# A change to a kernel

A Trainium2 kernel in raw Bass. Each change is traced through the code before it is run; then its result is given, and at the end why.

## The inputs

The reference program's inputs, by name, type and shape:

~~~text
L0_attn_x: float32 [4, 512, 512]
L0_attn_qkv: float32 [512, 1536]
L0_attn_o_proj: float32 [512, 512]
L0_attn_gamma: float32 [512]
L0_attn_beta: float32 [512]
L0_ffn_W1: float32 [2048, 512]
L0_ffn_W2: float32 [512, 2048]
L0_ffn_W3: float32 [2048, 512]
L1_attn_B: float32 [256, 512]
L1_attn_C: float32 [512, 256]
L1_attn_D: float32 [512]
L1_ffn_gate_w: float32 [1408, 512]
L1_ffn_up_w: float32 [1408, 512]
L1_ffn_down_w: float32 [512, 1408]
L1_ffn_gate_s: float32 [1408]
L1_ffn_up_s: float32 [1408]
L1_ffn_down_s: float32 [512]
~~~

## The kernel

This version passes the check below. Parts that the changes do not touch are left out, as marked.

~~~python
from contextlib import ExitStack
import numpy as np
import concourse.bass as bass
import concourse.mybir as mybir
from concourse.alu_op_type import AluOpType as ALU
F32 = mybir.dt.float32
F32R = mybir.dt.float32r
I32 = mybir.dt.int32
MAX = bass.bass_isa.ReduceOp.max
ACT = mybir.ActivationFunctionType
AX = mybir.AxisListType
P = 128
D = 512
KD = D // P
CH = 4
TOK = 512
TT = TOK // P
PT = 2 * TT
# ... lines 19 to 24 left out
KIB = 1024
UNITS = {"A": HA // P, "B": HB // P}
# ... lines 27 to 30 left out
W13_BASE = {"A": 0, "B": UNITS["A"], "S": UNITS["A"] + UNITS["B"]}
W2_BASE = {"A": 0, "B": BLOCKS["A"], "S": BLOCKS["A"] + BLOCKS["B"]}
PASSES = [("A", 0, 0), ("A", 0, 1), ("A", 2, 0), ("A", 2, 1), ("B", 3, 0), ("B", 3, 1), ("B", 5, 0), ("B", 5, 1)]
BEFORE_T, BEFORE_B, BEFORE_S = 2, 4, 6
# ... lines 35 to 37 left out
BX, BY, BZ, BW, BV, RING = 0, 1, 2, 3, 4, 5
# ... lines 39 to 41 left out
TWICE_IN, TURNED_EARLY = (12, 13, 14, 15), (13, 14, 15)
# ... lines 43 to 45 left out
LATE = {4: {}, 5: {0: (5, 6, 7)}, 6: {0: (1, 2), 1: (3,)}, 7: {0: (5, 6, 7)}}
FINISH = {4: {}, 5: {1: (0, 1), 2: (2, 3), 3: (4,), 4: (5, 6, 7)}, 6: {}, 7: {1: (0, 1), 2: (2, 3), 3: (4, 5, 6, 7)}}
STATS = {4: {0: (0, 1), 1: (2, 3), 2: (4, 5), 3: (6, 7)}, 5: {3: (0, 1, 2, 3), 4: (4, 5), 5: (None, None, 6, 7)},
# ... lines 49 to 53 left out
SWAPPED = (0, 2, 3)
BLOCK = 32
LANDED = 16 * 4
FIRST_CONVERSION = {5: 6, 6: 5, 7: 6}
TURNS = {4: (4, 5, 6, 7), 5: (5, 6, 7, 8), 6: (4, 5, 6, 7), 7: ()}
AHEAD = (0, 1, 2)
class Pass:
    def __init__(self, no, kind, li, pair, u0, v0, w2_0):
        self.no, self.kind, self.li, self.pair = no, kind, li, pair
        self.u0, self.v0, self.n, self.w2_0 = u0, v0, UNITS[kind], w2_0
# ... lines 64 to 67 left out
        self.turn_slots = TURNS.get(no, tuple(range(self.offset + 4, self.offset + 4 + PT // 2)))
        self.downs = [[] for _ in range(self.n + 1)]
        self.turns = [[] for _ in range(self.n + 1)]
class Plan:
    def __init__(self):
        self.passes, self.bank, self.free_by, self.user = [], {}, {}, {}
        self.lo_no, self.hid_set, self.w2_slot_free, self.before = {}, {}, {}, {}
        self.u = self.w2 = self.d = self.lo = self.uses = 0
        self.own, self.other, self.spare = [], [], 2
        self.turn = self.norm = PT
        self.norm_base = {}
        for no in range(len(PASSES)):
# ... lines 80 to 87 left out
        self.bank[key] = b = RING + 3 - banks + self.uses % banks
# ... lines 89 to 91 left out
    def add_pass(self, no):
        kind, li, pair = PASSES[no]
        ps = Pass(no, kind, li, pair, self.u, self.u + (no >= BEFORE_S), self.w2)
        self.passes.append(ps)
        if no not in (BEFORE_T - 1, len(PASSES) - 1):
            self.norm_base[no] = self.norm
            self.norm += PT
        tiles = {s: [] for s in range(ps.n + 1)}
# ... lines 100 to 104 left out
        for s in range(ps.n + 1):
            for g, i in tiles[s]:
                self.before[self.d] = newest.get(i)
                newest[i] = self.d
                if s == ps.n and kind == "B" and i < len(END_BANKS):
                    self.bank["d", self.d] = END_BANKS[i]
                    self.user[END_BANKS[i]] = ("d", self.d)
                    ps.downs[s].append((g, i, self.d))
                    self.d += 1
                else:
                    self.down(ps.downs[s], g, i, 3)
# ... lines 116 to 128 stand in the diff
                    self.turn += 1
        if kind == "B":
# ... lines 131 to 164 left out
        for what, c, tiles in STATE_ORDER:
# ... lines 166 to 182 left out
def build(nc, t):
    plan = Plan()
    passes = plan.passes
    w2_raw = nc.dram_tensor("w2_scratch", [HA // P, P, D], F32).ap()
    w13_kept = nc.dram_tensor("w13_kept", [W13_BASE["S"] + 1, P, 2 * 7 * 2 * P], F32).ap()
# ... lines 188 to 193 stand in the diff
        def sem(name):
            return ctx.enter_context(nc.semaphore(name))
# ... lines 196 to 203 left out
        def at(name, shape, dt, region, offset=0):
            return nc.alloc_sbuf_tensor_at(name, shape, dt, offset=where[region] + offset)
# ... lines 206 to 208 left out
        xs = at("xs", [P, 5, 2, TOK], F32, "xs")
        w13 = at("w13", [P, 2, 2, 14 * P], F32R, "w13")
        w2 = at("w2", [P, 4, 2, D], F32R, "w2")
        hid = at("hid", [P, 5, 2, TOK], F32R, "hid")
        hid_more = [at(f"hid_more{i}", [P, 2, TOK], F32R, "xs", (8 + 4 * i) * KIB) for i in range(2)]
        sg = at("sg", [P, 3, TOK], F32, "sg")
        xn = at("xn", [P, 4, D], F32, "xn")
# ... lines 216 to 225 left out
        LAST_W2 = W2_BASE["S"] + 1
# ... lines 227 to 229 left out
        q_hi = at("q_hi", [P, KD, TOK], F32R, "xc", 32 * KIB)
        q_lo = at("q_lo", [P, KD, TOK], F32R, "xc", 40 * KIB)
        v_hi = at("v_hi", [P, KD, D], F32R, "w2")
        v_lo = at("v_lo", [P, KD, D], F32R, "w2", 8 * KIB)
# ... lines 234 to 239 stand in the diff
        att_hi = [at(f"att_hi{i}", [P, KD, D], F32R, *att_at[i]) for i in range(4)]
        att_lo = [at(f"att_lo{i}", [P, KD, D], F32R, att_at[i][0], att_at[i][1] + 8 * KIB) for i in range(4)]
        fw_hi = [at(f"fw_hi{i}", [P, 4, D], F32R, *((("xc", 32 * KIB), ("w2", 0))[i])) for i in range(2)]
        fw_lo = [at(f"fw_lo{i}", [P, 4, D], F32R, *((("xc", 40 * KIB), ("w2", 8 * KIB))[i])) for i in range(2)]
        fw_tmp = at("fw_tmp", [P, 4, D], F32, "sp", 8 * KIB)
# ... lines 245 to 263 left out
        gamma, beta = small[:, 0:KD], small[:, KD:2 * KD]
# ... lines 265 to 286 left out
        ps_ = ctx.enter_context(nc.psum_tensor("psum", [P, 8, D], F32))
        def bank(b):
            return ps_[:, b, :]
# ... lines 290 to 297 left out
        kept13 = [sem(f"kept13_{i}") for i in range(2)]
        kept2 = [sem(f"kept2_{i}") for i in range(4)]
# ... lines 300 to 320 left out
        y_seeded, z_seeded, w_seeded, p5_kept, c22_ready = (sem("y_seeded"), sem("z_seeded"), sem("w_seeded"),
                                                            sem("p5_kept"), sem("c22_ready"))
        c11_read, c12_read, c21_read, c22_read = sem("c11_read"), sem("c12_read"), sem("c21_read"), sem("c22_read")
# ... lines 324 to 328 left out
        stats_ready, rstd_ready, xn_ready = sem("stats_ready"), sem("rstd_ready"), sem("xn_ready")
        swapped = sem("swapped")
        s_swapped, s_stored, s_in = sem("s_swapped"), sem("s_stored"), sem("s_in")
        turn_ready, turned, sums_ready = sem("turn_ready"), sem("turned"), sem("sums_ready")
        xc_hi_ready, xc_ready = sem("xc_hi_ready"), sem("xc_ready")
        skip_done, term_added = sem("skip_done"), sem("term_added")
        sn_ready, sturn_ready, s_hi_ready, s_ready = (sem("sn_ready"), sem("sturn_ready"), sem("s_hi_ready"),
# ... lines 336 to 343 stand in the diff
        att_done, att_added = sem("att_done"), sem("att_added")
        dve_step, pool_step, table_in = sem("dve_step"), sem("pool_step"), sem("table_in")
        freed = {"d": added, "n": turned, "s": s_ready}
# ... lines 347 to 361 stand in the diff
        for ps in passes[BEFORE_B:]:
# ... lines 363 to 411 left out
        def raw(n, r):
# ... lines 413 to 417 left out
        def w13_source(n):
            part = flat[:, 4:11, :] if odd(n) else flat[:, 1:8, :] if n < W13_BASE["S"] else flat[:, 0:7, :]
# ... lines 420 to 438 left out
        def s_tile(c, i):
            return xn[:, i, :] if c == 2 else y[:, i, :]
        def next_tile(c, i):
            return xn[:, i, :] if c == 0 else y[:, TT + i, :]
        def t_tile(n):
            h, j = n // 2, n % 2
# ... lines 445 to 452 stand in the diff
            if zero != "b":
# ... lines 454 to 462 left out
        def _(sp):
            def w13_part(v, block, cols, landed):
                sp.dma_start(w13[:, v % 2, 0, cols].bitcast(F32), w13_kept[block][:, cols]).then_inc(landed[v % 2], 16)
            def w13_load(v, block, second_before=None, with_low=True, low_before=False):
                if v < 2 * UNITS["A"]:
                    sp.wait_ge(kept13[block % 2], nth(block, 2))
                if block == W13_BASE["B"]:
                    for i in range(2):
                        sp.wait_ge(kept13[i], nth(W13_BASE["S"] - i, 2))
# ... lines 472 to 505 left out
            def flat_load(n):
                first, second = ((t["w1a"][n], t["w3a"][n]) if n < W13_BASE["B"] else (t["b"][0], t["b"][1])
                                 if n == W13_BASE["S"] else (t["gate"][n - W13_BASE["B"]], t["up"][n - W13_BASE["B"]]))
                landed, _ = raw_landed(n)
# ... lines 510 to 571 left out
            def turn_load(ps, k):
                c, cols = k // 2, slice(k % 2 * 2 * P, (k % 2 + 1) * 2 * P)
                sp.wait_ge(swapped, swaps_before(ps) + 2 * k + 2)
                if k:
                    sp.wait_ge(turn_in[ps.no], k * LANDED)
                elif SWAPPED.index(ps.no):
                    sp.wait_ge(*all_turned(SWAPPED[SWAPPED.index(ps.no) - 1] + 1))
                for a in range(P // BLOCK):
                    sp.dma_start(turn_scratch[:, :, :, a, :].rearrange("i b k t -> i (b k) t"),
                                 swap[a * BLOCK:(a + 1) * BLOCK, :, :, :, :].rearrange("p b k j i -> p (b k) (j i)")
                                 ).then_inc(turn_stored[ps.no], 16)
                sp.wait_ge(turn_stored[ps.no], (k + 1) * LANDED)
# ... lines 584 to 589 stand in the diff
                    rows = slice(h * P // BLOCK, (h + 1) * P // BLOCK)
# ... lines 591 to 593 left out
                sp.wait_ge(t_full, filled["v", 2, 1])
# ... lines 595 to 651 left out
            for ps in passes[1:]:
                if ps.no == BEFORE_T:
                    sp.wait_ge(mix_split_kept, 16 * len(MIX_IN))
                    sp.wait_ge(p4_done, T_UNITS)
                    for m in range(2):
                        sp.dma_start(mix_hi[m][:, :, :].rearrange("p k d -> p (k d)").bitcast(F32),
# ... lines 658 to 663 stand in the diff
                    early, late_low = ps.kind == "B" and s < 4, ps.kind == "B" and s in AHEAD
                    if s + 1 < ps.n:
                        w13_load(ps.v0 + s + 1, W13_BASE[ps.kind] + s + 1,
                                 ps.u0 + s - 1 if ps.kind == "B" and s else None, not early,
# ... lines 668 to 681 left out
                    if ps.no in SWAPPED and s in ps.norms:
                        turn_load(ps, ps.norms.index(s))
                    if ps.no == 1:
                        if s == 0:
                            sp.dma_start(half_down_s[:, :], t["down_s"]).then_inc(hds_in, 16)
                        if 1 <= s <= UNITS["B"] + 1:
# ... lines 688 to 694 stand in the diff
            for c in range(2):
                sp.wait_ge(x_final, 2 * PT + (c + 1) * TT)
                sp.dma_start(t["out"][:, c * TT:(c + 1) * TT, :], x[:, c * TT:(c + 1) * TT, :]).then_inc(out_done, 16)
            for i in range(PT):
                by_pool = sum(k <= i for k in FINISHED_BY_POOL)
                if i in FINISHED_BY_POOL:
                    sp.wait_ge(x_ended, by_pool)
                else:
                    sp.wait_ge(x_final, 3 * PT + i + 1 - by_pool)
                sp.dma_start(t["out"][:, PT + i, :], x[:, PT + i, :]).then_inc(out_done, 16)
            sp.wait_ge(out_done, 16 * (2 + PT))
        @block.tensor
        def _(pe):
# ... lines 708 to 742 left out
            def turn(source, b):
                for k in range(KD):
                    last = pe.transpose(ps_[:, b, k * P:(k + 1) * P], source[:, k * P:(k + 1) * P], ident[:, :])
                return last
            def bank_free(kind, n):
                user = plan.free_by[kind, n]
                if user:
                    pe.wait_ge(freed[user[0]], user[1] + 1)
# ... lines 751 to 759 left out
            def rest_wait(ps, s):
                v = ps.v0 + s
                pe.wait_ge(w13_rest_in[v % 2], nth(v - passes[1].v0, 2))
            def weights_wait(ps, s, exact):
# ... lines 764 to 766 left out
                else:
                    pe.wait_ge(w13_in[v % 2], nth(v - passes[1].v0, 2))
                    if ps.kind == "A":
                        rest_wait(ps, s)
                    if not exact:
                        pe.wait_ge(w13_lo_in[v % 2], nth(v - passes[1].v0, 2))
# ... lines 773 to 780 stand in the diff
                    pe.wait_ge(tanh_ready, 2 * CH)
                if after_ternary(ps, s):
                    pe.wait_ge(added, ended_before(ps, END_BANKS.index(BX)))
                if u:
                    pe.wait_ge(c11_read, u)
# ... lines 786 to 788 left out
            def fifth_product(ps, s, exact):
                u = ps.u0 + s
                weights_wait(ps, s, exact)
                if u:
                    pe.wait_ge(p5_kept, u)
# ... lines 794 to 800 left out
                if after_ternary(ps, s):
                    pe.wait_ge(added, ended_before(ps, END_BANKS.index(BV)))
# ... lines 803 to 838 left out
            def group_wait(ps, g):
                for b in ps.groups[g]:
# ... lines 841 to 843 left out
                    else:
                        pe.wait_ge(w2_in[n % 4], nth(n - BLOCKS["A"], 4))
            def down(ps, g, i, d, exact):
                onto = ps.kind == "B" and g == len(ps.groups) - 1
                if onto:
                    pe.wait_ge(seeded, seeds_before(ps) + SEED_ORDER.index(i) + 1)
# ... lines 850 to 854 left out
            def fill(ps, tiles, exact):
                g = len(ps.groups) - 2
                group_wait(ps, g)
                for i in tiles:
                    pe.wait_ge(seeded, seeds_before(ps) + SEED_ORDER.index(i) + 1)
                    last = group(ps, g, i, plan.bank["d", ps.downs[-1][i][2]], False, False, exact,
                                 i == FILL_ORDER[0])
                if tiles[-1] == FILL_ORDER[-1]:
# ... lines 863 to 878 stand in the diff
                        if ps.kind == "B":
                            fill(ps, FILL_ORDER[:1], exact)
                        second_half(ps, s, exact)
                        turn_tiles(ps, s)
                    if ps.no == 0 and s == 2:
# ... lines 884 to 896 stand in the diff
                for g, i, d in ps.downs[ps.n]:
                    down(ps, g, i, d, exact)
            def state_up(c, j):
                b, v, m = 2 * (c % 2) + j, S_UNIT, s_blocks(c).start
                if c < 2:
                    pe.wait_ge(xc_ready, conv_base(BEFORE_S) - 4 + 2 * c + 2)
                    if j == 0:
                        pe.wait_ge(c11_read, S_UNIT)
# ... lines 905 to 908 left out
                        pe.wait_ge(added, ended_before(passes[BEFORE_S], END_BANKS.index(BZ if c else BY)))
# ... lines 910 to 912 left out
                if c == 0 and j == 0:
                    pe.wait_ge(w13_in[v % 2], nth(v - passes[1].v0, 2))
                    pe.wait_ge(w13_rest_in[v % 2], nth(v - passes[1].v0, 2))
                    pe.wait_ge(w13_lo_in[v % 2], nth(v - passes[1].v0, 2))
# ... lines 917 to 958 left out
            def pair_wait(key):
                w = t_use[key]
                if w >= 2:
                    pe.wait_ge(t_free, w - 1)
                return w % 2 * 2
# ... lines 964 to 992 left out
            def attend(c, i):
                if i % 2 == 0:
                    pe.wait_ge(t_free, t_use["v", c, i // 2] + 1)
                pe.wait_ge(p_ready, TT * c + i + 1)
                for k in range(i + 1):
                    ks = slice(k * P, (k + 1) * P)
                    h = p_at(c, i)
# ... lines 1000 to 1015 stand in the diff
                pe.wait_ge(mix_in[0], 32)
# ... lines 1017 to 1019 left out
                for c in range(CH):
                    v_pair(c, 0)
                    pe.wait_ge(t_free, t_use["q", c, 1] + 1)
                    if c == 0:
                        pe.wait_ge(p5_kept, T_UNITS)
# ... lines 1025 to 1034 left out
                            attend(c, i)
                        break
# ... lines 1037 to 1049 stand in the diff
            def start_turns(c):
                for i in range(TT):
                    n = TT * c + i
                    pe.wait_ge(xn_ready, n + 1)
# ... lines 1054 to 1057 left out
                    turn(xn[:, i, :], (BV if c else BX) + i).then_inc(turn_ready, 1)
# ... lines 1059 to 1090 left out
        def _(act):
            copy, AF = nc.scalar.activation, ACT
# ... lines 1093 to 1152 left out
            def w13_split(n):
# ... lines 1154 to 1161 left out
                else:
                    if n == W13_BASE["B"]:
                        act.wait_ge(xc_ready, 14)
                    else:
                        act.wait_ge(kept13[(n - 1) % 2], nth(n - 1, 2))
                    out = prep13[:, 0, :]
                copy(out, w13_source(n), AF.Copy).then_inc(w13_hi_ready, 1)
            def w2_split(n):
                act.wait_ge(w2raw_in[n % 2], nth(n, 2))
                if n < BLOCKS["A"]:
                    if n == 0:
                        act.wait_ge(fw_full, 16)
                    if n >= 4:
                        act.wait_ge(down_ready, plan.w2_slot_free[n] + 1)
                        act.wait_ge(kept2[n % 4], nth(n - 4, 4))
                    out = w2[:, n % 4, 0, :]
                else:
                    if n == LAST_W2:
                        act.wait_ge(w13_ready, W13_BASE["S"] + 1)
                    elif n > BLOCKS["A"]:
                        act.wait_ge(kept2[(n - 1) % 4], nth(n - 1, 4))
                    out = (prep2_last if n == LAST_W2 else prep2)[:, 0, :]
                copy(out, w2_in_raw[:, n % 2, :], AF.Copy).then_inc(w2_hi_ready, 1)
            def low_parts(k):
                act.wait_ge(w13_ready, W13_BASE["B"] + k + 1)
                act.wait_ge(w2_ready, W2_BASE["B"] + k + 1)
                parts = [prep13[:, 1, 0:7 * P], prep13[:, 1, 7 * P:], prep2[:, 1, :]]
                for i, part in enumerate(parts):
                    if k or i:
# ... lines 1191 to 1221 stand in the diff
            def seed_y(u):
                act.wait_ge(p1_done, u + 1)
# ... lines 1224 to 1227 left out
                copy(bank(BY), bank(BX), AF.Copy).then_inc(y_seeded, 1)
            def keep_p5(u, ps=None):
# ... lines 1230 to 1241 left out
                copy(own(u), bank(BV), AF.Copy).then_inc(p5_kept, 1)
# ... lines 1243 to 1280 left out
            def seed_w(u):
# ... lines 1282 to 1286 left out
                copy(bank(BW), bank(BY), AF.Copy).then_inc(w_seeded, 1)
            def silu_c12(ps, s):
# ... lines 1289 to 1292 left out
                if u == S_UNIT:
                    act.wait_ge(skip_done, 2 * PT)
                copy(other(u), bank(BZ), AF.Silu, scale=gate_scale(ps, s)).then_inc(c12_read, 1)
            def up_slot(ps, s):
# ... lines 1297 to 1308 left out
                if u == 0:
                    convert(ps, 5)
                    convert(ps, 6)
# ... lines 1312 to 1325 stand in the diff
                    if s > 1:
                        low_parts(s - 2)
# ... lines 1328 to 1335 stand in the diff
                    if ps.no == 0 and s == ps.norms[0]:
                        act.wait_ge(mix_split_kept, 32)
                    norm_pair(ps, ps.norms.index(s))
# ... lines 1339 to 1344 left out
                    fw_scale(3, 3)
                if ps.no == 1 and s == UNITS["B"] + 1:
# ... lines 1347 to 1373 stand in the diff
                    user, n = plan.free_by["d", d]
                    act.wait_ge(freed[user], n + 1)
                else:
                    reader = {BX: c11_read, BV: p5_kept, BZ: c12_read, BY: c22_ready, BW: c21_read}[plan.bank["d", d]]
                    act.wait_ge(reader, ps.u0 + ps.n)
                act.wait_ge(added, plan.before[d] + 1)
                copy(bank(plan.bank["d", d]), y[:, i, :], AF.Copy).then_inc(seeded, 1)
# ... lines 1381 to 1385 left out
            def ternary_slot(ps, s):
                u, last, ahead = ps.u0 + s, s == ps.n - 1, s in AHEAD
                if after_ternary(ps, s):
                    act.wait_ge(added, ended_before(ps, END_BANKS.index(BY)))
# ... lines 1390 to 1498 left out
            def pair_hi(key, dst):
                w = t_use[key]
                act.wait_ge(t_full, filled[key])
                for i in range(2):
                    copy(dst[:, 2 * key[2] + i, :], bank(w % 2 * 2 + i), AF.Copy).then_inc(att_hi_ready, 1)
            def numerators(c, i):
# ... lines 1505 to 1508 left out
                copy(sg[:, i % 2, 0:n], ps_[:, 4 + i, 0:n], AF.Exp, bias=negmax[:, i:i + 1], scale=SCORE_SCALE,
                     accum_out=rowsum[:, i:i + 1]).then_inc(exp_ready, 1)
            def p_hi(c, i):
                act.wait_ge(p_full, TT * c + i + 1)
                if i >= 2 and c + 1 < CH:
# ... lines 1514 to 1536 stand in the diff
                pair_hi(("q", 0, 1), q_hi)
                for c in range(CH):
# ... lines 1539 to 1554 left out
                    if not more:
                        convert(passes[BEFORE_T], 1)
                        convert(passes[BEFORE_T], 2)
# ... lines 1558 to 1571 stand in the diff
                    if more:
                        pair_hi(("q", c + 1, 1), q_hi)
                    if c == 2:
                        convert(passes[BEFORE_T], 0)
# ... lines 1576 to 1578 left out
            copy(low_max[:, 1:2], minus_half[:, 0:1], AF.Silu).then_inc(table_in, 1)
            act.wait_ge(had_in, 16)
            copy(had, had_raw[:, :], AF.Copy).then_inc(had_ready, 1)
            copy(neg_had, had_raw[:, :], AF.Copy, scale=-1.0).then_inc(had_ready, 1)
# ... lines 1583 to 1634 left out
        def _(pool):
# ... lines 1636 to 1724 left out
            for k in FINISHED_BY_POOL:
                _, i, d = passes[-1].downs[-1][k]
# ... lines 1727 to 1729 left out
        def _(dve):
            tt = nc.vector.tensor_tensor
# ... lines 1732 to 1737 left out
            def norm_stats(tiles=range(TT)):
                c = events[0] % CH
                if tiles[0] == 0 and events[0]:
                    dve.wait_ge(stats_ready, events[0])
                for i in tiles:
                    last = nc.vector.bn_stats(stats[:, i, :], x[:, c * TT + i, :])
                link(last)
                for i in tiles:
                    last = nc.vector.bn_aggr(meanvar[:, c * TT + i, :], stats[:, i, :])
                if tiles[-1] == TT - 1:
                    last.then_inc(stats_ready, 1)
                    events[0] += 1
# ... lines 1750 to 1889 left out
            def gated_second(ps, s):
                u, scale = ps.u0 + s, up_scale(ps, s)
# ... lines 1892 to 1895 left out
            def gated_first(ps, s):
                u, scale = ps.u0 + s, up_scale(ps, s)
                dve.wait_ge(c11_read, u + 1)
# ... lines 1899 to 1904 left out
            def second_stats(h):
                dve.wait_ge(fn_ready, 2 * h + 2)
                if h:
                    dve.wait_ge(stats2_ready, h)
                for j in range(2):
                    last = nc.vector.bn_stats(stats2[:, j, :], first_norm_tile(h, j))
                link(last)
                if h:
                    dve.wait_ge(rstd2_ready, h)
# ... lines 1914 to 1926 stand in the diff
                if u == 0:
# ... lines 1928 to 1933 left out
                elif ps.no == 0 and s + 1 < UNITS["A"]:
# ... lines 1935 to 1944 stand in the diff
                        convert(following, 1)
# ... lines 1946 to 1951 left out
                for k, (g, i, d) in enumerate(ps.downs[s]):
                    add_tile(ps, g, i, d)
                    if k == (TT - 1 if ps.no == 0 else 1):
# ... lines 1955 to 1963 stand in the diff
                    middle(ps, s, at)
# ... lines 1965 to 1975 left out
                if not last:
# ... lines 1977 to 1980 left out
                    if u == 1:
# ... lines 1982 to 1987 stand in the diff
                if ps.no == 0 and s != 1 and s + 2 < UNITS["A"]:
# ... lines 1989 to 2008 left out
            def tail(ps):
                following, m = follower(ps), 4
                tiles = ps.downs[ps.n]
# ... lines 2012 to 2017 left out
            def extra(ps, s, n):
                late, final, tiles = (table[ps.no].get(s, ()) for table in (LATE, FINISH, STATS))
# ... lines 2020 to 2100 left out
            def ternary_end(ps):
                tiles, m = ps.downs[-1], 2
# ... lines 2103 to 2130 left out
            def state_add(c, i):
                _, tile, d = plan.s_downs[c][i]
# ... lines 2133 to 2197 left out
            def pair_lo(key, dst_hi, dst_lo):
# ... lines 2199 to 2203 left out
                last.then_inc(t_free, 1)
# ... lines 2205 to 2212 left out
            def p_lo(c, i):
# ... lines 2214 to 2217 left out
                tt(hid[:, h, 1, 0:n], ps_[:, 4 + i, 0:n], hid[:, h, 0, 0:n], ALU.subtract).then_inc(p_ready, 1)
            def attended(c, i):
                link(nc.vector.reciprocal(rowinv[:, i:i + 1], rowsum[:, i:i + 1]))
                at_x = x[:, c * TT + i, :]
                dve.wait_ge(att_done, TT * c + i + 1)
# ... lines 2223 to 2237 stand in the diff
                    dve.wait_ge(xn_ready, 2 * PT + TT * c + i + 1)
# ... lines 2239 to 2246 stand in the diff
                pair_lo(("q", 0, 1), q_hi, q_lo)
                for c in range(CH):
# ... lines 2249 to 2251 left out
                        maxima(c, i)
                    p_lo(c, 0)
# ... lines 2254 to 2261 stand in the diff
                    pair_lo(("v", c, 1), v_hi, v_lo)
                    if not more:
# ... lines 2264 to 2270 left out
                        convert(passes[BEFORE_T], 5)
                        attended(c, 3)
                        break
# ... lines 2274 to 2287 stand in the diff
                    attended(c, 2)
                    pair_lo(("q", c + 1, 1), q_hi, q_lo)
# ... lines 2290 to 2390 left out
~~~

## The check

Each version is built for the chip and then run in the instruction-level simulator with its race detector on. The run must end, and the outputs must be finite and agree with the reference within bounds. A version can fail by a data race, a semaphore race, a deadlock, NaN or inf, wrong values, a read of memory that it has not written, or a refusal by the build. The simulator fills memory that was never written with NaN and refuses most reads of bytes that still belong to an earlier tile.

## Change 1, to the kernel above

~~~diff
--- before.py
+++ after.py
@@ -116,13 +116,7 @@
                 if i == PT - 1:
                     for b in ps.groups[g]:
                         self.w2_slot_free[self.w2 + b + 4] = self.d - 1
-            if no == BEFORE_T - 1:
-                if s in TURNED_EARLY:
-                    for j, b in enumerate((BV, BX)):
-                        n = 2 * TURNED_EARLY.index(s) + j
-                        self.bank["t", n] = b
-                        ps.turns[s].append((n, n))
-            elif no < len(PASSES) - 1 and no not in SWAPPED and s in ps.turn_slots:
+            if BEFORE_T <= no < len(PASSES) - 1 and no not in SWAPPED and s in ps.turn_slots:
                 for j in range(2):
                     self.use(("n", self.turn), 3)
                     ps.turns[s].append((self.turn, 2 * ps.turn_slots.index(s) + j))
@@ -188,6 +182,7 @@
     w2_kept = nc.dram_tensor("w2_kept", [W2_BASE["S"] + 2, P, 2 * D], F32).ap()
     turn_scratch = nc.dram_tensor("turn_scratch", [BLOCK, P // BLOCK, KD, P // BLOCK, 2 * BLOCK], F32).ap()
     s_scratch = nc.dram_tensor("s_scratch", [2, KD, 2 * P // BLOCK, BLOCK, P // BLOCK, 2 * BLOCK], F32).ap()
+    x_scratch = nc.dram_tensor("x_scratch", [2, KD, P // BLOCK, BLOCK, P // BLOCK, 2 * BLOCK], F32).ap()
     mix_raw = nc.dram_tensor("mix_raw", [2, P, KD * D], F32).ap()
     mix_kept = nc.dram_tensor("mix_kept", [2, P, 2, KD * D], F32).ap()
     with ExitStack() as ctx:
@@ -234,6 +229,8 @@
         xt_hi = [at(f"xt_hi{i}", [P, KD, TOK], F32R, r) for i, r in enumerate(("xs", "sp"))]
         xt_lo = [at(f"xt_lo{i}", [P, KD, TOK], F32R, r, 8 * KIB) for i, r in enumerate(("xs", "sp"))]
         xnb = at("xnb", [P, 4, D], F32, "hid", 8 * KIB)
+        xt_swap = [at(f"xt_swap{i}", [P, KD, P // BLOCK, BLOCK, 2], F32, "xn", 4 * i * KIB) for i in range(2)]
+        xt_raw = [at(f"xt_raw{i}", [P, KD, 2 * P], F32, *((("xs", 16 * KIB), ("hid", 16 * KIB))[i])) for i in range(2)]
         s_swap = at("s_swap", [P, 2, KD, P // BLOCK, BLOCK, 2], F32, "hid", 8 * KIB)
         att_raw = [at(f"att_raw{i}", [P, KD, D], F32, *((("xc", 48 * KIB), ("w13", 16 * KIB))[i])) for i in range(2)]
         att_at = [("xc", 0), ("xc", 16 * KIB), ("w13", 0), ("hid", 0)]
@@ -336,8 +333,8 @@
                                                       sem("s_ready"))
         fn_ready, stats2_ready, rstd2_ready = sem("fn_ready"), sem("stats2_ready"), sem("rstd2_ready")
         xnb_ready, y_added = sem("xnb_ready"), sem("y_added")
-        tt_ready, affine_ready, xt_hi_ready, xt_ready = (sem("tt_ready"), sem("affine_ready"), sem("xt_hi_ready"),
-                                                         sem("xt_ready"))
+        affine_ready, xt_hi_ready, xt_ready = sem("affine_ready"), sem("xt_hi_ready"), sem("xt_ready")
+        xt_swapped, xt_stored, xt_in = sem("xt_swapped"), sem("xt_stored"), [sem(f"xt_in{i}") for i in range(2)]
         t_full, t_free, att_hi_ready = sem("t_full"), sem("t_free"), sem("att_hi_ready")
         score_ready, max_ready, exp_ready, p_full, p_ready = (sem("score_ready"), sem("max_ready"), sem("exp_ready"),
                                                               sem("p_full"), sem("p_ready"))
@@ -347,15 +344,11 @@
         T_UNITS = passes[BEFORE_T].u0
         T_DOWNS = plan.downs_before_t
         S_UNIT, S_W2 = plan.s_unit, plan.s_w2
-        t_use = {("x", 1, 1): 0, ("q", 0, 0): 1, ("q", 0, 1): 2}
+        t_use = {("q", 0, 0): 0, ("q", 0, 1): 1}
         for c in range(CH):
-            extra = {0: [("x", 2, 0), ("q", 1, 0), ("x", 2, 1), ("q", 1, 1)],
-                     1: [("x", 3, 0), ("q", 2, 0), ("x", 3, 1), ("q", 2, 1)],
-                     2: [("q", 3, 0), ("q", 3, 1)], 3: []}[c]
-            for key in [("v", c, 0), ("v", c, 1)] + extra:
+            for key in [("v", c, 0), ("v", c, 1)] + [("q", c + 1, j) for j in range(2) if c + 1 < CH]:
                 t_use[key] = len(t_use)
-        products = [key for key in t_use if key[0] in "qv"]
-        filled = {key: n + 1 for n, key in enumerate(products)}
+        filled = {key: n + 1 for n, key in enumerate(t_use)}
         def nth(n, slots):
             return 16 * (n // slots + 1)
         last_nth, landed = {}, [0, 0]
@@ -445,8 +438,18 @@
             return xn[:, 2 + j, :] if h < 4 else xnb[:, 2 * (h % 2) + j, :]
         def p_at(c, i):
             return i % 2 if c + 1 < CH else i
+        def first_norm_half(h):
+            return 0 if h < 4 else h % 2
         def first_norm_tile(h, j):
-            return xn[:, j, :] if h < 4 else xn[:, 2 * (h % 2) + j, :]
+            return xn[:, 2 * first_norm_half(h) + j, :]
+        def raw_half(h):
+            return h % 2 if h >= 4 else 0
+        def raw_loads(h):
+            return LANDED * sum(raw_half(i) == raw_half(h) for i in range(h + 1))
+        def xt_cols(tile, h):
+            return tile[h // 2 % 2][:, :, h % 2 * 2 * P:(h % 2 + 1) * 2 * P].rearrange("p k (i t) -> p k i t", i=2)
+        def raw_cols(h):
+            return xt_raw[raw_half(h)][:, :, :].rearrange("p k (t i) -> p k i t", i=2)
         block = ctx.enter_context(nc.Block())
         def three(pe, out, a_hi, a_lo, b_hi, b_lo, start, stop, zero=None, onto=False):
             pe.matmul(out, a_hi, b_hi, start=start, stop=False, skip_group_check=onto)
@@ -584,6 +587,24 @@
                 for b in range(P // BLOCK):
                     sp.dma_start(xs[b * BLOCK:(b + 1) * BLOCK, 2 * c:2 * c + 2, :, cols].rearrange("p h k t -> p (h k) t"),
                                  turn_scratch[:, b, :, :, :].rearrange("i k a t -> i k (a t)")).then_inc(turn_in[ps.no], 16)
+            def xt_store(h):
+                sp.wait_ge(xt_swapped, 2 * h + 2)
+                if h >= 2:
+                    sp.wait_ge(xt_in[raw_half(h - 2)], raw_loads(h - 2))
+                sp.dma_start(x_scratch[h % 2].rearrange("k a i b t -> (a i) k (b t)"),
+                             xt_swap[first_norm_half(h)][:, :, :, :, :].rearrange("p k b t j -> p k (b t j)")
+                             ).then_inc(xt_stored, 16)
+            def xt_load(h):
+                if h:
+                    sp.wait_ge(xt_ready, 2 * (h if h <= 4 else h - 1))
+                else:
+                    sp.wait_ge(kept2[(LAST_W2 - 1) % 4], nth(LAST_W2 - 1, 4))
+                sp.wait_ge(xt_stored, 16 * (h + 1))
+                for b in range(P // BLOCK):
+                    sp.dma_start(xt_raw[raw_half(h)][b * BLOCK:(b + 1) * BLOCK, :, :].rearrange(
+                                     "p k (a t) -> p (k a) t", t=2 * BLOCK),
+                                 x_scratch[h % 2][:, :, :, b, :].rearrange("k a i t -> i (k a) t")
+                                 ).then_inc(xt_in[raw_half(h)], 16)
             def s_turn(c):
                 for h in range(2):
                     sp.wait_ge(s_swapped, TT * c + 2 * h + 2)
@@ -658,6 +679,11 @@
                                      mix_kept[m][:, 0, :]).then_inc(mix_in[m], 16)
                         sp.dma_start(mix_lo[m][:, :, :].rearrange("p k d -> p (k d)").bitcast(F32),
                                      mix_kept[m][:, 1, :]).then_inc(mix_in[m], 16)
+                    for h in (4, 6):
+                        for i in range(2):
+                            xt_store(h + i)
+                        for i in range(2):
+                            xt_load(h + i)
                     for c in range(2):
                         s_turn(c)
                 for s in range(ps.n):
@@ -688,7 +714,12 @@
                             w13_out(W13_BASE["B"] + s - 1)
                             w2_out(W2_BASE["B"] + s - 1)
                             if s == UNITS["B"] + 1:
+                                xt_store(0)
                                 w2_out(LAST_W2)
+                                xt_load(0)
+                        elif s in TWICE_IN:
+                            xt_store(TWICE_IN.index(s))
+                            xt_load(TWICE_IN.index(s))
                     if ps.no == BEFORE_S - 1 and s == 1:
                         sp.wait_ge(xc_ready, conv_base(ps.no) + 7)
                         sp.dma_start(skip_row[:, :], t["skip_d"]).then_inc(skip_in, 16)
@@ -773,8 +804,6 @@
             def first_product(ps, s, exact):
                 u = ps.u0 + s
                 weights_wait(ps, s, exact)
-                if ps.no == BEFORE_T - 1 and s - 1 in TURNED_EARLY:
-                    pe.wait_ge(xt_ready, 2 * TURNED_EARLY.index(s - 1) + 2)
                 if ps.no == BEFORE_T and s == 0:
                     pe.wait_ge(t_free, len(t_use))
                 if ps.no == BEFORE_S and s == 0:
@@ -863,16 +892,10 @@
                     last.then_inc(fill_done, 1)
             def turn_tiles(ps, s):
                 for n, tile in ps.turns[s]:
-                    if ps.no == BEFORE_T - 1:
-                        pe.wait_ge(p5_kept if plan.bank["t", n] == BV else c11_read, ps.u0 + s + 1)
-                        pe.wait_ge(xnb_ready, n + 1)
-                        turn(t_tile(n), plan.bank["t", n]).then_inc(tt_ready, 1)
-                    else:
-                        bank_free("n", n)
-                        pe.wait_ge(xn_ready, plan.norm_base[ps.no] + tile + 1)
-                        turn(xn[:, tile % 4, :], plan.bank["n", n]).then_inc(turn_ready, 1)
+                    bank_free("n", n)
+                    pe.wait_ge(xn_ready, plan.norm_base[ps.no] + tile + 1)
+                    turn(xn[:, tile % 4, :], plan.bank["n", n]).then_inc(turn_ready, 1)
             def run(ps, exact=False):
-                early = ps.no == BEFORE_T - 1
                 for s in range(ps.n):
                     first_half(ps, s, exact)
                     if s == ps.n - 1:
@@ -884,13 +907,10 @@
                         pe.wait_ge(fw_out, 16)
                     if ps.no == BEFORE_T and s == 2:
                         pe.wait_ge(att_added, CH * TT)
-                    for k, (g, i, d) in enumerate(ps.downs[s]):
+                    for g, i, d in ps.downs[s]:
                         down(ps, g, i, d, exact)
-                        if early and k == 0 and s < ps.n - 1:
-                            turn_tiles(ps, s)
                     if s < ps.n - 1:
-                        if not early:
-                            turn_tiles(ps, s)
+                        turn_tiles(ps, s)
                         second_half(ps, s, exact)
                 if ps.kind == "B":
                     fill(ps, FILL_ORDER[1:], exact)
@@ -1000,16 +1020,10 @@
                     last = three(pe, bank(4 + i), hid[:, h, 0, ks], hid[:, h, 1, ks], v_hi[:, k, :], v_lo[:, k, :],
                                  k == 0, k == i)
                 last.then_inc(att_done, 1)
-            def x_turn(c, h):
-                b, n = pair_wait(("x", c, h)), TT * c + 2 * h
-                pe.wait_ge(xnb_ready, n + 2)
-                turn(t_tile(n), b)
-                turn(t_tile(n + 1), b + 1).then_inc(tt_ready, 2)
             def attention():
                 pe.wait_ge(c11_read, T_UNITS)
                 pe.wait_ge(c22_ready, T_UNITS)
-                pe.wait_ge(xt_ready, 2 * len(TURNED_EARLY))
-                x_turn(1, 1)
+                pe.wait_ge(xt_ready, TT)
                 pe.wait_ge(w_seeded, T_UNITS)
                 pe.wait_ge(c12_read, T_UNITS)
                 pe.wait_ge(c21_read, T_UNITS)
@@ -1037,13 +1051,9 @@
                     attend(c, 0)
                     attend(c, 1)
                     p_transpose(c, 2)
-                    if c < 2:
-                        x_turn(c + 2, 0)
                     pe.wait_ge(xt_ready, TT * (c + 2))
                     q_pair(c + 1, 0)
                     p_transpose(c, 3)
-                    if c < 2:
-                        x_turn(c + 2, 1)
                     attend(c, 2)
                     q_pair(c + 1, 1)
                     attend(c, 3)
@@ -1191,31 +1201,34 @@
                         act.wait_ge(low_ready, 3 * k + i)
                     copy(low_abs[:, 0:D if i == 2 else 7 * P], part.bitcast(F32), AF.Abs,
                          accum_out=low_sum[:, 3 * k + i:3 * k + i + 1]).then_inc(low_ready, 1)
-            affined = [0]
-            def affine(tiles):
+            def xt_high(h):
+                raw = xt_raw[raw_half(h)]
+                act.wait_ge(xt_in[raw_half(h)], raw_loads(h))
                 for k in range(KD):
-                    part = ps_[:, tiles, k * P:(k + 1) * P]
-                    last = copy(part, part, AF.Identity, bias=beta[:, k:k + 1], scale=gamma[:, k:k + 1])
+                    last = copy(raw[:, k, :], raw[:, k, :], AF.Identity, bias=beta[:, k:k + 1], scale=gamma[:, k:k + 1])
                 last.then_inc(affine_ready, 1)
-                affined[0] += 1
-                act.wait_ge(affine_ready, affined[0])
-            def xt_high(n, b):
-                c, i = n // TT, n % TT
-                copy(xt_hi[c % 2][:, :, i * P:(i + 1) * P], bank(b).rearrange("p (k t) -> p k t", k=KD),
-                     AF.Copy).then_inc(xt_hi_ready, 1)
+                act.wait_ge(affine_ready, h + 1)
+                if h == 0:
+                    act.wait_ge(kept13[W13_BASE["S"] % 2], nth(W13_BASE["S"], 2))
+                    act.wait_ge(kept2[(LAST_W2 - 1) % 4], nth(LAST_W2 - 1, 4))
+                if h == 2:
+                    act.wait_ge(kept2[LAST_W2 % 4], nth(LAST_W2, 4))
+                copy(xt_cols(xt_hi, h), raw_cols(h), AF.Copy).then_inc(xt_hi_ready, 1)
             def first_norm(h):
                 before = h if h < 5 else h - 1
                 if before:
                     act.wait_ge(y_added, 2 * before)
                     act.wait_ge(stats2_ready, before)
-                if h >= 4:
-                    act.wait_ge(tt_ready, PT)
+                if h == 5:
+                    act.wait_ge(xt_swapped, 2 * 4)
+                elif h:
+                    act.wait_ge(xt_stored, 16 * (h if h < 5 else h - 1))
                 for j in range(2):
                     normalise(CH + h // 2, 2 * (h % 2) + j, first_norm_tile(h, j)).then_inc(fn_ready, 1)
             def second_norm(h):
                 act.wait_ge(rstd2_ready, h + 1)
                 if 0 < h < 4 or h >= 6:
-                    act.wait_ge(tt_ready, 2 * h if h < 4 else 2 * h - 2)
+                    act.wait_ge(xt_swapped, 2 * h if h < 4 else 2 * h - 2)
                 for j in range(2):
                     copy(t_tile(2 * h + j), first_norm_tile(h, j), AF.Identity, bias=shift2[:, 2 * (h % 2) + j:2 * (h % 2) + j + 1],
                          scale=rstd2[:, 2 * (h % 2) + j:2 * (h % 2) + j + 1]).then_inc(xnb_ready, 1)
@@ -1312,14 +1325,16 @@
                     fw_scale(3, 1)
                 elif ps.no == 0 and s + 1 < UNITS["A"]:
                     w13_split(s + 1)
-                if ps.no == BEFORE_T - 1 and s in TWICE_IN:
-                    first_norm(TWICE_IN.index(s))
+                if ps.no == BEFORE_T - 1 and s == TWICE_IN[0]:
+                    first_norm(0)
                 if preparing and s == 1:
                     w13_split(W13_BASE["B"])
                 if last and following:
                     convert(following, 0)
                     convert(following, 1)
                 silu_c11(ps, s)
+                if ps.no == BEFORE_T - 1 and s in TWICE_IN[1:]:
+                    first_norm(TWICE_IN.index(s))
                 if ps.no == 0 and s > 1:
                     w2_split(s)
                 if preparing:
@@ -1328,8 +1343,8 @@
                         w13_split(W13_BASE["B"] + s - 1)
                     w2_split(W2_BASE["B"] + s - 1)
                 if ps.no == BEFORE_T - 1:
-                    if not last:
-                        turned_early(ps, s)
+                    if s in TURNED_EARLY and not last:
+                        xt_high(TURNED_EARLY.index(s))
                     if s in TWICE_IN and not last:
                         second_norm(TWICE_IN.index(s))
                 elif s in ps.norms:
@@ -1347,27 +1362,17 @@
                     w2_split(LAST_W2)
                 if ps.no == 0 and s in MIX_IN:
                     mix_high(MIX_IN.index(s))
+                if last and ps.no == BEFORE_T - 1:
+                    second_norm(TWICE_IN.index(s))
                 if last:
                     hid_high(u, 0)
                     if following:
                         convert(following, 3)
                     if ps.no == BEFORE_T - 1:
-                        turned_early(ps, s)
+                        xt_high(TURNED_EARLY.index(s))
                     act.wait_ge(down_ready, ps.downs[s][-1][2] + 1)
                 if u != 1:
                     hid_high(u, 1)
-                if last and ps.no == BEFORE_T - 1:
-                    second_norm(TWICE_IN.index(s))
-            def turned_early(ps, s):
-                for n, _ in ps.turns[s]:
-                    b = plan.bank["t", n]
-                    act.wait_ge(tt_ready, n + 1)
-                    affine(b)
-                    if n == 0:
-                        act.wait_ge(kept13[W13_BASE["S"] % 2], nth(W13_BASE["S"], 2))
-                        act.wait_ge(kept2[(LAST_W2 - 1) % 4], nth(LAST_W2 - 1, 4))
-                        act.wait_ge(kept2[LAST_W2 % 4], nth(LAST_W2, 4))
-                    xt_high(n, b)
             def seed(ps, i):
                 _, _, d = ps.downs[-1][i]
                 if plan.bank["d", d] >= RING:
@@ -1514,23 +1519,17 @@
                     act.wait_ge(att_done, TT * c + i - 1)
                 n = (i + 1) * P
                 copy(hid[:, p_at(c, i), 0, 0:n], ps_[:, 4 + i, 0:n], AF.Copy).then_inc(att_hi_ready, 1)
-            def x_turn(c, h):
-                b, n = t_use["x", c, h] % 2 * 2, TT * c + 2 * h
-                act.wait_ge(tt_ready, n + 2)
-                affine(slice(b, b + 2))
-                for j in range(2):
-                    xt_high(n + j, b + j)
             def s_norm(c):
                 for i in range(TT):
                     if c == 0:
                         act.wait_ge(y_added, 2 * PT)
                         act.wait_ge(stats2_ready, PT)
-                        act.wait_ge(xnb_ready, 2 * PT)
+                        act.wait_ge(xt_stored, 16 * PT)
                     else:
                         act.wait_ge(s_swapped, i + 1)
                     normalise(2 * CH + c, i, xn[:, i, :]).then_inc(xn_ready, 1)
             def attention():
-                x_turn(1, 1)
+                xt_high(3)
                 pair_hi(("q", 0, 0), q_hi)
                 first_norm(4)
                 first_norm(5)
@@ -1558,14 +1557,14 @@
                     pair_hi(("v", c, 1), v_hi)
                     p_hi(c, 2)
                     if c < 2:
-                        x_turn(c + 2, 0)
+                        xt_high(2 * c + 4)
                     if c == 2:
                         s_norm(1)
                     if more:
                         pair_hi(("q", c + 1, 0), q_hi)
                     p_hi(c, 3)
                     if c < 2:
-                        x_turn(c + 2, 1)
+                        xt_high(2 * c + 5)
                     if c == 0:
                         first_norm(6)
                         first_norm(7)
@@ -1914,13 +1913,17 @@
                 for j in range(2):
                     last = nc.vector.bn_aggr(meanvar2[:, j, :], stats2[:, j, :])
                 last.then_inc(stats2_ready, 1)
-            def xt_low(n, b):
-                c, i = n // TT, n % TT
-                dve.wait_ge(xt_hi_ready, n + 1)
-                early = 2 * len(TURNED_EARLY)
-                dve.wait_ge(affine_ready, n + 1 if n < early else early + (n - early) // 2 + 1)
-                return tt(xt_lo[c % 2][:, :, i * P:(i + 1) * P], bank(b).rearrange("p (k t) -> p k t", k=KD),
-                          xt_hi[c % 2][:, :, i * P:(i + 1) * P], ALU.subtract).then_inc(xt_ready, 1)
+            def xt_swap_pair(h, tiles=(0, 1)):
+                dve.wait_ge(y_added, 2 * h + 2)
+                for j in tiles:
+                    dve.wait_ge(xnb_ready, 2 * h + 2)
+                    nc.vector.transpose(xt_swap[first_norm_half(h)][:, :, :, :, j],
+                                        t_tile(2 * h + j).rearrange("p (k b t) -> p k b t", k=KD, b=P // BLOCK)
+                                        ).then_inc(xt_swapped, 1)
+            def xt_low(h):
+                dve.wait_ge(xt_hi_ready, h + 1)
+                dve.wait_ge(affine_ready, h + 1)
+                tt(xt_cols(xt_lo, h), raw_cols(h), xt_cols(xt_hi, h), ALU.subtract).then_inc(xt_ready, 2)
             def up_slot(ps, s):
                 u, following, last = ps.u0 + s, follower(ps), s == ps.n - 1
                 early, preparing = ps.no == BEFORE_T - 1, ps.no == 1 and 1 <= s <= UNITS["B"] + 1
@@ -1935,10 +1938,12 @@
                     w13_split(s + 1)
                 if u == 1:
                     w13_sums(s + 2)
-                if early and s in TWICE_IN:
-                    second_stats(TWICE_IN.index(s))
+                if early and s == TWICE_IN[0]:
+                    second_stats(0)
                 if preparing and s == 1:
                     w13_split(W13_BASE["B"])
+                if early and last:
+                    second_stats(TWICE_IN.index(s))
                 if last:
                     if following:
                         convert(following, 0)
@@ -1955,9 +1960,12 @@
                         middle(ps, s, at)
                     if last and k % 2 and following:
                         convert(following, 2 + k // 2)
-                    if early and ps.turns[s] and k >= 2:
-                        n, _ = ps.turns[s][k - 2]
-                        xt_low(n, plan.bank["t", n])
+                    if early and s in TWICE_IN[1:] and not last and k == 0:
+                        second_stats(TWICE_IN.index(s))
+                    if early and s in TURNED_EARLY and k == TT - 1:
+                        xt_low(TURNED_EARLY.index(s))
+                    if early and last and k < 2:
+                        xt_swap_pair(TWICE_IN.index(s), (k,))
                 if last:
                     hid_low(u, 1)
                 if not ps.downs[s]:
@@ -1982,6 +1990,8 @@
                         w2_split(0)
                         w2_split(1)
                     hid_low(u, 1)
+                    if early and s in TWICE_IN:
+                        xt_swap_pair(TWICE_IN.index(s))
                     if swapping and ps.no == 0:
                         swap_pair(ps, ps.norms.index(s))
                     hid_low(u, 0)
@@ -2223,15 +2233,9 @@
                 dve.wait_ge(y_added, TT * c + i + 1)
                 nc.vector.scalar_tensor_tensor(at_x, bank(4 + i), rowinv[:, i:i + 1], at_x, ALU.mult,
                                                ALU.add).then_inc(att_added, 1)
-            def x_turn(c, h):
-                b, n = t_use["x", c, h] % 2 * 2, TT * c + 2 * h
-                xt_low(n, b)
-                xt_low(n + 1, b + 1)
-                dve.wait_ge(xt_ready, n + 2)
-                dve.engine_nop().then_inc(t_free, 1)
             def s_turn(c):
                 if c == 0:
-                    dve.wait_ge(tt_ready, 2 * PT)
+                    dve.wait_ge(xt_swapped, 2 * PT)
                 else:
                     dve.wait_ge(s_stored, 32)
                 for i in range(TT):
@@ -2239,8 +2243,8 @@
                     nc.vector.transpose(s_swap[:, i // 2, :, :, :, i % 2],
                                         xn[:, i, :].rearrange("p (k b t) -> p k b t", k=KD, b=P // BLOCK)).then_inc(s_swapped, 1)
             def attention():
-                x_turn(1, 1)
                 norm_stats()
+                xt_low(3)
                 pair_lo(("q", 0, 0), q_hi, q_lo)
                 second_stats(4)
                 second_stats(5)
@@ -2254,8 +2258,9 @@
                     p_lo(c, 1)
                     if c == 2:
                         s_turn(0)
-                    if c == 0:
-                        norm_stats()
+                    if c < 2:
+                        xt_swap_pair(2 * c + 4)
+                        xt_swap_pair(2 * c + 5)
                     if c == 3:
                         for m in range(1, 3):
                             convert(passes[BEFORE_T], m)
@@ -2274,14 +2279,16 @@
                     attended(c, 0)
                     attended(c, 1)
                     p_lo(c, 2)
+                    if c == 0:
+                        norm_stats()
                     if c < 2:
-                        x_turn(c + 2, 0)
+                        xt_low(2 * c + 4)
                     if c == 2:
                         s_turn(1)
                     pair_lo(("q", c + 1, 0), q_hi, q_lo)
                     p_lo(c, 3)
                     if c < 2:
-                        x_turn(c + 2, 1)
+                        xt_low(2 * c + 5)
                     if c == 0:
                         second_stats(6)
                         second_stats(7)
~~~

### Trace

1. The hunks, in order.
- Plan: the early PE turns of pass 1 (BEFORE_T - 1 = 1) go; their banks BV/BX lose that use.
- `x_scratch`: new DRAM, two halves by `h % 2`.
- `xt_swap` (over "xn"), `xt_raw` (over "xs" 16 KiB and "hid" 16 KiB).
- Semaphores: `tt_ready` goes; `xt_swapped`, `xt_stored` (one), `xt_in` (two) come.
- `t_use`, `filled`: the "x" keys go.
- Helpers for halves, loads and columns.
- SP: `xt_store`, `xt_load`, called singly in pass 1 and in pairs for h = 4,5 and 6,7.
- PE: x turns and waits dropped; `xt_ready` waits remain.
- ACT: `xt_high`; `first_norm`, `second_norm` and `s_norm` wait on the new semaphores.
- DVE: `xt_swap_pair`, `xt_low`, moved `second_stats` and `norm_stats`.

2. Sizes. `xt_swap` is [P, 4, 4, 32, 2] fp32: 4·4·32·2·4 = 4096 B a partition. At "xn" offsets 0 and 4 KiB, copy 0 covers xn tiles 0,1 and copy 1 tiles 2,3 (2 KiB each). `xt_raw` is [P, 4, 256] fp32 = 4 KiB; in "hid" at 16 KiB it is hid index 4, while xnb covers 2 and 3 and `p_at` is 0 or 1 for c < 3. The loads into that half are h = 5, 7, inside c < 2. No overlap there.

3. Who writes `xt_swap` over xn? `xt_swap_pair(h)` waits `y_added` 2h+2 and `xnb_ready` 2h+2, so by then `second_norm` has read the first-norm tile. For h < 4 it writes copy 0, tiles 0,1, while its source `t_tile` is tiles 2,3; for h = 5 it writes copy 1 with its source in xnb. DVE transposes 32×32 blocks only, as the Trainium skill's vector-engine page states, and the two-DMA trip moves the blocks. The store puts partition (a,i) to x_scratch[k,a,i,b,(t j)], and the load for block b reads [k,a,i,b,t] onto partition b·32+i, columns (k, a, t). After the block transpose, a swap partition a·32+i at block b, position t holds in[a·32+t, b·32+i]. So raw partition b·32+i gets feature b·32+i, token a·32+t, pair interleaved innermost. `raw_cols` undoes "(t i)" into i, t with t running over 128. The layout is right.

4. Pass 1 trips. Slot 12: `xt_store(0)` waits `xt_swapped` 2, from `xt_swap_pair(0)` on DVE in that slot; then `xt_load(0)` waits `xt_stored` 16. Only one store can have been issued. Slot 13: store 1 follows load 0's wait on the same SP queue, and load 1 waits 32; at most 32 can exist. Slots 14 and 15 give 48 and 64 likewise. Each wait needs every store issued so far, so no other increment can meet it.

5. Could SP block pass 1? The s+1 weights are asked for earlier in the iteration. At s = 13, store 1 needs the end of slot 13 and load 1 needs `xt_ready` 2, from `xt_low(0)` at k = 3 of slot 13. ACT's `xt_high(0)` in slot 13 needs load 0, already issued at s = 12. At slot 15, `second_norm(3)` comes before `hid_high`, and `xt_high(2)` needs load 2, issued at s = 14. No cycle appears in the printed lines.

6. `xt_in` counts. `raw_loads(0..3)` = 64, 128, 192, 256 on `xt_in[0]`; h = 4, 6 give 320, 384 there, and h = 5, 7 give 64, 128 on `xt_in[1]`. Load 1 waits `xt_ready` 2, which comes after `xt_low(0)` and so after ACT saw 64; later loads repeat that (8, 8, 10, 12 for h = 4..7). No two loads on one semaphore overlap. This one closes.

7. The paired part. SP runs `for h in (4, 6)`: `xt_store(4)`, `xt_store(5)`, `xt_load(4)`, `xt_load(5)`. Store 4 waits `xt_swapped` 10 and `xt_in[0]` 192; store 5 waits `xt_swapped` 12 and `xt_in[0]` 256. Both increment the one `xt_stored`, then at 64. `xt_load(4)` waits `xt_stored` at `16 * (h + 1)` = 80, and only then reads x_scratch[0].

8. Is store 5 ordered after store 4's completion by anything? Its wait `xt_swapped` 12 needs `xt_swap_pair(5)`. That needs `xnb_ready` 12 and `y_added` 12, which lead back to `first_norm(5)`. For h = 5 that function waits `xt_swapped` 8, not `xt_stored`. `xt_swap_pair(5)` writes copy 1, so it need not wait for store 4's read of copy 0. `xt_in[0]` 256 is load 3. No chain holds store 4's increment.

9. So at the 80 wait both DMAs may be in flight: store 5's 16 alone takes 64 to 80 while store 4 is unfinished. Issue on one SP queue does not order completion: the Trainium skill's DMA page states that completion is not FIFO per issuing engine, and that two DMAs in flight sharing a semaphore let an intermediate wait pass early.

10. The same value is waited on elsewhere. `first_norm(6)` waits `xt_stored` at 16·5 = 80 before overwriting xn tiles 0,1, which store 4 reads as `xt_swap[0]`. Store 5 can meet that too. Then `xt_load(6)` waits 112 with store 7 already issued: the same shape. `first_norm(7)` at 96 and `s_norm` at 128 count every store issued by then.

11. Attention deadlock check. DVE's `xt_swap_pair(4)` and `(5)` come early in c = 0, before `xt_low(4)`; ACT's `xt_high(4)` comes after `first_norm(5)`. Load 4 waits `xt_ready` 8 from `xt_low(3)`, run at the start. Stores 6 and 7 need `first_norm(6)` and `(7)`, late in c = 0, and `xt_swap_pair(6)` at c = 1. The order is consistent. The omitted POOL lines giving `y_added` are not decisive here.

12. Weighing. Layout, aliasing and the pass 1 trips hold. The remaining fault is that the waits at 80 and 112 on the single `xt_stored` can be met by either of two unordered DMA increments. It stands in the structure whatever the timing, and the detector meets it at `xt_load(4)` or `first_norm(6)`. The data race on x_scratch[0] or xn would follow from it. The forecast is a semaphore race.

Verdict before the run: it fails with a semaphore race (chance of passing: 8 in 100).

### Result

The version failed with a semaphore race.

~~~text
SemaphoreRace: SP (I-685) waits for semaphore $238 xt_stored >= 80, which can be met by SP (I-679) (incremented it to 80) and also by SP (I-682) (incremented it to 96): on hardware the wait may pass after either.
~~~

## Trying a fix

Steps 7 to 10 found this fault. I-685 is the wait of `xt_load(4)` for 80, I-679 is store 4, which reaches 80, and I-682 is store 5, which reaches 96. Stores 6 and 7 repeat it at 112. Each store must follow the previous store's completion, and one wait in `xt_store` mends both pairs and the wait in `first_norm(6)`.

~~~diff
--- before.py
+++ after.py
@@ -590,4 +590,6 @@
             def xt_store(h):
                 sp.wait_ge(xt_swapped, 2 * h + 2)
+                if h:
+                    sp.wait_ge(xt_stored, 16 * h)
                 if h >= 2:
                     sp.wait_ge(xt_in[raw_half(h - 2)], raw_loads(h - 2))
~~~

Store h is issued only once `xt_stored` has reached 16 * h, so its increment comes after every increment that a wait for 80 or 112 counts, on SP and on ACT alike. The targets stay as they are. The added wait needs only DMAs already issued, so it closes no cycle. The risk is a second fault behind the first, in the reuse of `xt_raw`, `xn` or `xt_hi` during attention, where some ordering lines are left out. Chance of passing: 77 in 100.

The patched version passed the check.

The run confirms that the added wait in `xt_store` cures the fault on all printed `xt_stored` waits; the patched version was not run on a chip. Stores 4 and 5, and 6 and 7, no longer overlap. The wait in `first_norm(6)` needed no mending for its data: in c = 0 ACT runs `xt_high(5)` first, which waits for load 5, and SP issues load 5 only after its own wait for 96, the full count of stores 4 and 5. "Each store must follow the previous store's completion" is too strong: a separate semaphore for each store of a pair would also tell the two apart. In pass 1 the new wait repeats one that `xt_load` already made.

## Why change 1 failed

The deciding rule is in the Trainium skill's DMA page: completion is not FIFO per issuing engine, and a semaphore shared by DMAs in flight does not tell at an intermediate count which of them has landed. Before the change these turns were made by PE and counted on `tt_ready`, with no store or load.

A chip would be exposed: `xt_load(4)` could read stale `x_scratch[0]`, and `xt_load(6)` likewise at 112 (not run).

The trace in hindsight. Steps 7 to 9 decided it, and they hold: the base of 64, two stores issued before one load, and a wait at 80 that either can meet. Recounted, the 10 and 12 on `xt_swapped`, the 192 and 256 on `xt_in[0]`, and the 80 and 112 on `xt_stored` hold too. Step 1 is wrong on `filled`: before the change it was already built from the "q" and "v" keys alone, so only `t_use` lost "x" keys. Step 3 calls the trip two DMAs, but it is one store and four loads, one load for each block. Step 10 is wrong on `first_norm(6)`: both stores have completed before it, because ACT has already waited in `xt_high(5)` for load 5, which SP issues after its wait for 96. So step 12's data race on xn would not follow, and its doubt about which wait is met first has one answer: the message names an SP wait, which fits `xt_load(4)`. The failing run did not reach step 10's 112 at `xt_load(6)`; in the patched version store 7 is issued only after store 6 has brought the count to 112. Step 11 left the POOL lines open, and the passing run met no deadlock there.

To carry over. When single DMA store-and-load trips become pairs of stores before their loads, check whether any wait orders the second store after the first one's completion; if none does, and the second store is not ordered after the wait for the first either, that wait on a shared semaphore can be met by the second.
